# A change to a kernel

A Trainium2 kernel in raw Bass. Each change is traced through the code before it is run; then its result is given, and at the end why.

## The inputs

From the reference program:

~~~python
kernel_name = 'mk_perceiver_d1_seqx_r4_5a2f39'
~~~

The reference program's inputs, by name, type and shape:

~~~text
x: float32 [2, 256, 512]
ctx_2048: float32 [2, 4096, 512]
itok_BxS_0_1023: int32 [2, 256]
L0_xattn_W_kvc: float32 [512, 128]
L0_xattn_W_dq: float32 [512, 192]
L0_xattn_W_uq: float32 [192, 2048]
L0_xattn_W_qr: float32 [192, 1024]
L0_xattn_W_uk: float32 [128, 2048]
L0_xattn_W_kr: float32 [128, 64]
L0_xattn_W_uv: float32 [128, 2048]
L0_xattn_W_o: float32 [2048, 512]
L0_attn_Wq: float32 [512, 1024]
L0_attn_Wk: float32 [512, 512]
L0_attn_Wv: float32 [512, 512]
L0_attn_Wo: float32 [1024, 512]
L0_ffn_w_gate: float32 [1408, 512]
L0_ffn_w_up: float32 [1408, 512]
L0_ffn_w_down: float32 [512, 1408]
L0_ffn_up_reorder_index: int32 [512]
L0_ffn_down_reorder_index: int32 [1408]
~~~

## The kernel

This version passes the check below. Parts that the changes do not touch are left out, as marked.

~~~python
from contextlib import ExitStack
import numpy as np
import concourse.bass as bass
from concourse import mybir
F32 = mybir.dt.float32
BF16 = mybir.dt.bfloat16
I32 = mybir.dt.int32
U32 = mybir.dt.uint32
ALU = mybir.AluOpType
ACT = mybir.ActivationFunctionType
AX = mybir.AxisListType
P = 128
B, S, D = 2, 256, 512
LK = 4096
NT = B * S // P
TPB = S // P
DC = D // P
H, HD, KVC, QC, R = 16, 128, 128, 192, 64
QLO, QHI = P, QC - P
LOOKBACK = 8
WIN = LOOKBACK + 1
GQ = P // H
NG = P // GQ
GK = WIN * GQ
GN = 96
XSCALE = 1.0 / float(np.sqrt(np.float32(HD + R)))
NEG = -1e30
NH, NKV, AD = 16, 8, 64
REP = NH // NKV
SOFTCAP = 50.0
ASCALE = 256.0 ** -0.5
VW = 96
FI = 1408
NB = FI // P
FCH = [(0, 3), (3, 3), (6, 3), (9, 2)]
NCH = len(FCH)
FW = 3 * P
NPC = NB + D // P
FP8_MAX = 448.0
EPS = 1e-5
HG = 4
QUANT = [[(0, 1), (1, 1), (2, 1)], [(3, 1), (4, 1), (5, 2)], [(7, 1), (8, 1), (9, 2)], [(11, 1), (12, 1), (13, 3)]]
class Slot:
    def __init__(self, t, free, done, read):
        self.t, self.free, self.done, self.read = t, free, done, read
class Banks:
    def __init__(self, tensors, done, read):
        self.tensors, self.done, self.read = tensors, done, read
        self.n, self.n_done, self.n_read = 0, [0] * len(tensors), [0] * len(tensors)
        self.slots = {}
    def take(self, key):
        assert key not in self.slots, key
        i = self.n % len(self.tensors)
        self.n += 1
        free = (self.read[i], self.n_read[i])
        self.n_done[i] += 1
        self.n_read[i] += 1
        s = Slot(self.tensors[i], free, (self.done[i], self.n_done[i]), (self.read[i], self.n_read[i]))
        self.slots[key] = s
        return s
class Own:
    def __init__(self, sem):
        self.sem, self.n = sem, 0
    def inc(self, ins):
        self.n += 1
        ins.then_inc(self.sem, 1)
def on_act(kind, i):
    return i % 2 == 0
def chunk(i):
    return FCH[i][0] * P, FCH[i][1] * P
class Arena:
    def __init__(self, nc, at):
        self.nc, self.at = nc, at
    def put(self, name, shape, dt=F32):
        size = int(np.prod(shape[1:])) * (2 if dt == BF16 else 4)
        t = self.nc.alloc_sbuf_tensor_at(name, shape, dt, offset=self.at)
        self.at += (size + 31) // 32 * 32
        return t
def build(nc, a, out):
    with ExitStack() as es:
        T, A, V, G, SP = nc.tensor, nc.scalar, nc.vector, nc.gpsimd, nc.sync
        def sem(name):
            return es.enter_context(nc.semaphore(name))
        banks = Banks([es.enter_context(nc.psum_tensor(f"ps{i}", [P, 512], F32)) for i in range(7)],
                      [sem(f"s_ps_done{i}") for i in range(7)], [sem(f"s_ps_read{i}") for i in range(7)])
        obank = Banks([es.enter_context(nc.psum_tensor("psO", [P, 512], F32))], [sem("s_po_done")], [sem("s_po_read")])
        at, ot_at = banks.slots, obank.slots
        m = Arena(nc, (nc.sbuf_base + 31) // 32 * 32)
        ident, identb = m.put("ident", [P, P]), m.put("identb", [P, P], BF16)
# ... lines 90 to 93 left out
        seg, beg, upos, bstart = (m.put(n, [P, NT]) for n in ("seg", "beg", "upos", "bstart"))
        idxc, idxr, di = m.put("idxc", [P, NT], I32), m.put("idxr", [P, NT], I32), m.put("di", [P, NB], I32)
        wsc = m.put("wsc", [P, 2 * NB + D // P])
        wst = [m.put(f"wst{i}", [P, 6]) for i in range(2)]
        at_rows = m.at
        cg, rt = m.put("cg", [P, WIN * D]), m.put("rt", [P, WIN * 2 * R])
        at_quant = m.at
        wr = [m.put(f"wr{i}", [P, FI]) for i in range(2)]
        wm, wb = m.put("wm", [P, FI], BF16), m.put("wb", [P, FI], BF16)
        at_fold = m.at
        g_lo, g_hi = m.put("g_lo", [P, H * KVC]), m.put("g_hi", [P, H * KVC])
        at_vo = m.at
# ... lines 106 to 113 left out
        kc, kr = m.put("kc", [P, NG * GK + GN - GK]), m.put("kr", [P, NG * GK + GN - GK])
        rtT, kn = m.put("rtT", [P, WIN * P]), m.put("kn", [P, NG * KVC])
# ... lines 116 to 118 left out
        qa, qr, qn, oc = (m.put(n, [P, P * H]) for n in ("qa", "qr", "qn", "oc"))
# ... lines 120 to 143 left out
        qT, kT = m.put("qT", [P, NH * S]), m.put("kT", [P, NKV * S])
# ... lines 145 to 151 left out
        TU = 2
# ... lines 153 to 162 left out
        qrows = nc.dram_tensor("q_rows", (FI, 2 * D), BF16).ap()
        qdown = nc.dram_tensor("q_down", (D, FI), BF16).ap()
        scales = nc.dram_tensor("q_scales", (2 * NB + D // P, P), F32).ap()
        ld = {n: sem("s_ld_" + n) for n in (
            "ident", "segi", "bstart", "pat", "wdq", "x1", "tab", "wkvc", "wkr", "wqr", "wq", "wk", "wv", "wao", "tri", "cg", "rt", "di",
            "qwg", "qwu", "qwd", "wsg", "wsu", "wsd")}
        ld_w = [{n: sem(f"s_ld_{n}{s}") for n in ("uq_lo", "uq_hi", "uk", "uv", "wo")} for s in range(2)]
        ld_wr, ld_wd = [sem(f"s_ld_wr{i}") for i in range(2)], [sem(f"s_ld_wd{i}") for i in range(2)]
        put_wb, put_sc = sem("s_put_wb"), sem("s_put_sc")
        stored = [sem(f"s_stored{u}") for u in range(TU)]
        s_half, s_var, s_rstd, s_hN = sem("s_half"), sem("s_var"), sem("s_rstd"), sem("s_hN")
        s_idx, s_eg, s_zero, s_msk, s_qn = sem("s_idx"), sem("s_eg"), sem("s_zero"), sem("s_msk"), sem("s_qn")
        s_rot, s_exp, s_rec, s_prob, s_qcz = sem("s_rot"), sem("s_exp"), sem("s_rec"), sem("s_prob"), sem("s_qcz")
        s_identb, s_v1, s_srot, s_sn = sem("s_identb"), sem("s_v1"), sem("s_srot"), sem("s_sn")
        s_px, s_tri = sem("s_px"), sem("s_tri")
        s_wtop, s_wmag, s_wout, s_wsc = sem("s_wtop"), sem("s_wmag"), sem("s_wout"), sem("s_wsc")
        s_xtop, s_xscaled, s_xmagic, s_xadded, s_xq = (
            sem(n) for n in ("s_xtop", "s_xscaled", "s_xmagic", "s_xadded", "s_xq"))
        s_gws, s_silu, s_ttop, s_tscaled, s_tmagic, s_tadded, s_tq, s_ot, s_x1 = (
            sem(n) for n in ("s_gws", "s_silu", "s_ttop", "s_tscaled", "s_tmagic", "s_tadded", "s_tq", "s_ot", "s_x1"))
        dve, act = Own(sem("s_dve_own")), Own(sem("s_act_own"))
        def take(key, ring=banks):
            ps = ring.take(key)
            if ps.free[1]:
                T.wait_ge(*ps.free)
            return ps
        def by_hq(buf, h0, n):
            return buf[:].rearrange("p (q h) -> p h q", h=H)[:, h0:h0 + n, :]
        def matmuls(parts):
            for o, terms in parts:
                for n, (l, rh) in enumerate(terms):
                    ins = T.matmul(o, l, rh, start=n == 0, stop=n == len(terms) - 1)
            return ins
        def pe_head_transposes(h):
            s, e, r = h // HG % 2, h % HG * HD, h // HG // 2 + 1
            ps = take(("tr", h))
            for k, o, n in (("uq_lo", 0, P), ("uq_hi", P, QHI), ("uk", QC, P), ("uv", QC + P, P)):
                if h % HG == 0:
                    T.wait_ge(ld_w[s][k], 16 * r)
                ins = T.transpose(ps.t[:, o:o + n], wset[s][k][:, e:e + HD], ident[0:n, 0:n])
            ins.then_inc(ps.done[0], 1)
        def pe_head_fold(h):
            s, e, r = h // HG % 2, h % HG * D, h // HG // 2 + 1
            t = tw[h % 2]
            pg = take(("g", h))
            T.wait_ge(*at["tr", h].read)
            matmuls([(pg.t[:, 0:P], [(t[:, 0:P], t[:, QC:QC + P])]),
                     (pg.t[0:QHI, P:2 * P], [(t[:, P:QC], t[:, QC:QC + P])])]).then_inc(pg.done[0], 1)
            pv = take(("vo", h))
            if h % HG == 0:
                T.wait_ge(ld_w[s]["wo"], 16 * r)
            matmuls([(pv.t[:], [(t[:, QC + P:QC + 2 * P], wset[s]["wo"][:, e:e + D])])]).then_inc(pv.done[0], 1)
        def pe_h_transpose(key, no):
            ps = take(key)
            T.wait_ge(s_hN, no + 1)
            for k in range(DC):
                ins = T.transpose(ps.t[:, k * P:(k + 1) * P], hN[:, k * P:(k + 1) * P], ident[:])
            ins.then_inc(ps.done[0], 1)
        def pe_window_transposes(ti, s):
            for jj in range(3):
                ps = take(("wt", ti, 3 * s + jj))
                for k in range(DC):
                    o = (3 * s + jj) * D + k * P
                    ins = T.transpose(ps.t[:, k * P:(k + 1) * P], cg[:, o:o + P], ident[:])
                ins.then_inc(ps.done[0], 1)
        def pe_key_latents(ti, s):
            ps = take(("kl", ti, s))
            for jj in range(3):
                T.wait_ge(*at["wt", ti, 3 * s + jj].read)
            cb = ct[(3 * ti + s) % 2]
            matmuls([(ps.t[:, 0:3 * P], [(wkvc[:, k * KVC:(k + 1) * KVC], cb[:, k * 3 * P:(k + 1) * 3 * P])
                                         for k in range(DC)])]).then_inc(ps.done[0], 1)
        def pe_output_projection(ti):
            po = take(("xo", ti), obank)
            for n in range(4):
                T.wait_ge(*at["oc", ti, n].read)
            ov = oc[:].rearrange("p (q h) -> p h q", h=H)
            matmuls([(po.t[:], [(ov[:, h, :], vo[:, h * D:(h + 1) * D]) for h in range(H)])]).then_inc(po.done[0], 1)
        def pe_cross(ti):
# ... lines 242 to 279 left out
            for s in range(3):
                ps = take(("kr", ti, s))
                T.wait_ge(*at["kl", ti, s].read)
                matmuls([(ps.t[:, 0:3 * P], [(wkr[:], kc[:, s * 3 * P:(s + 1) * 3 * P])])]).then_inc(ps.done[0], 1)
            for n in range(4):
                ps = take(("qT", ti, n))
                T.wait_ge(s_qn, 2 * ti + n // 2 + 1)
                for i in range(4):
                    ins = T.transpose(ps.t[:, i * P:(i + 1) * P], qn[:, (4 * n + i) * P:(4 * n + i + 1) * P], ident[:])
                ins.then_inc(ps.done[0], 1)
            for n in range(4):
                T.wait_ge(*at["qa", ti, n].read)
                T.wait_ge(*at["qT", ti, n].read)
            for s in range(3):
                T.wait_ge(*at["kr", ti, s].read)
            T.wait_ge(s_msk, ti + 1)
            if ti == 0:
                T.wait_ge(s_eg, 1)
                T.wait_ge(s_zero, 1)
            for n in range(4):
                ps = take(("sc", ti, n))
                matmuls([(ps.t[:, i * GN:(i + 1) * GN],
                          [(eg[:, g * P:(g + 1) * P], msk[:]),
                           (qa[:, g * P:(g + 1) * P], kc[:, g * GK:g * GK + GN]),
                           (qr[:, g * P:(g + 1) * P], kr[:, g * GK:g * GK + GN])])
                         for i, g in enumerate(range(4 * n, 4 * n + 4))]).then_inc(ps.done[0], 1)
                ps = take(("kn", ti, n))
                for i in range(4):
                    g = 4 * n + i
                    ins = T.transpose(ps.t[0:GK, i * P:(i + 1) * P], kc[:, g * GK:(g + 1) * GK], ident[:])
                ins.then_inc(ps.done[0], 1)
            if ti:
                pe_output_projection(ti - 1)
            for n in range(4):
                T.wait_ge(*at["kn", ti, n].read)
            pe_weights_transposed(ti, 0)
            for n in range(4):
# ... lines 317 to 323 left out
        def pe_weights_transposed(ti, n):
            ps = take(("pT", ti, n))
            T.wait_ge(s_prob, 4 * ti + n + 1)
            for i in range(4):
                ins = T.transpose(ps.t[0:GK, i * P:(i + 1) * P], pr[n][:, i * GK:(i + 1) * GK], ident[:])
            ins.then_inc(ps.done[0], 1)
# ... lines 330 to 357 left out
        def pe_att_scores(b, kh):
            q3 = qT[:, kh * REP * S:(kh + 1) * REP * S].rearrange("p (r q) -> p r q", r=REP)
            p0 = take(("s0", b, kh))
            matmuls([(p0.t[:], [(kT[:, kh * S:kh * S + P], qT[:, kh * REP * S:(kh + 1) * REP * S])])]).then_inc(p0.done[0], 1)
            p1 = take(("s1", b, kh))
            matmuls([(p1.t[:, 0:REP * P], [(kT[:, kh * S + P:(kh + 1) * S], q3[:, :, P:S])])]).then_inc(p1.done[0], 1)
        def pe_att_values(b, kh):
            y = take(("y", b, kh))
            T.wait_ge(s_tri, NKV * b + kh + 1)
            x = px[kh % 3]
            va, vb = v1[:, kh * VW:(kh + 1) * VW], v1[:, (NKV + kh) * VW:(NKV + kh + 1) * VW]
            parts = [(y.t[:, r * VW:(r + 1) * VW], [(x[:, r * S:r * S + P], va)]) for r in range(REP)]
            parts += [(y.t[:, (REP + r) * VW:(REP + r + 1) * VW],
                       [(x[:, r * S + P:(r + 1) * S], va), (x[:, REP * S + r * P:REP * S + (r + 1) * P], vb)])
                      for r in range(REP)]
            matmuls(parts).then_inc(y.done[0], 1)
# ... lines 374 to 445 left out
        def tensor_program():
# ... lines 447 to 459 left out
            for step in range(NT // TU):
                pe_ffn(step)
        def copy_out(dst, ps, src):
            A.wait_ge(*ps.done)
            A.activation(dst, src, ACT.Copy).then_inc(ps.read[0], 1)
        def act_cross(ti):
            for m in range(9):
# ... lines 467 to 471 left out
                    ps = at["wt", ti, m]
                    copy_out(cb[:].rearrange("p (k j q) -> p k j q", k=DC, j=3)[:, :, m % 3, :], ps,
                             ps.t[:].rearrange("p (k q) -> p k q", k=DC))
            copy_out(hT[:], at["hT", ti], at["hT", ti].t[:])
            for s in range(3):
                if on_act("rt", s):
                    ps = at["rt", ti, s]
# ... lines 479 to 483 left out
            A.wait_ge(*pq.done)
            A.activation(qc[:, 0:P], pq.t[:, 0:P], ACT.Copy)
            A.activation(qc[0:QHI, P:2 * P], pq.t[0:QHI, P:2 * P], ACT.Copy).then_inc(pq.read[0], 1)
            act_quant(*QUANT[ti][0])
            for key, dst in (("qa", qa), ("qT", qr)):
                for n in range(4):
                    if on_act(key, n):
                        ps = at[key, ti, n]
                        copy_out(by_hq(dst, 4 * n, 4), ps, ps.t[:].rearrange("p (h q) -> p h q", h=4))
            act_quant(*QUANT[ti][1])
            for n in range(4):
                A.wait_ge(*at["sc", ti, n].read)
                A.activation(pr[n][:], pr[n][:], ACT.Exp, scale=XSCALE).then_inc(s_exp, 1)
                if on_act("kn", n):
                    ps = at["kn", ti, n]
                    if ti == 0 and n == 0:
                        A.wait_ge(s_zero, 1)
                    copy_out(kn[0:GK, n * 512:(n + 1) * 512], ps, ps.t[0:GK, :])
            act_quant(*QUANT[ti][2])
            for n in range(4):
                ps = at["pT", ti, n]
                if n >= 2:
                    A.wait_ge(*at["oc", ti, n - 2].done)
                copy_out(pt[n % 2][0:GK, :], ps, ps.t[0:GK, :])
        def act_quant(first, count):
            for p in range(first, min(first + count, NPC)):
                segs, e = (2, 2 * D) if p < NB else (1, FI)
                w, s, n = wr[p % 2], wst[p % 2], e // segs
                A.wait_ge(s_wtop, p + 1)
                if p:
                    A.wait_ge(s_wout, p)
                for k in range(segs):
                    act.inc(A.activation(w[:, k * n:(k + 1) * n], w[:, k * n:(k + 1) * n], ACT.Copy, scale=s[:, 4 + k:5 + k]))
                A.wait_ge(act.sem, act.n)
                A.activation(wm[:, 0:e], w[:, 0:e], ACT.Abs, scale=2.0 ** 20).then_inc(s_wmag, 1)
        def act_project(b, t):
            ps = at["sv", b * TPB + t]
            if b:
                A.wait_ge(*at["y", b - 1, NKV - 1].done)
            copy_out(v1[:, t * (NKV * VW):(t + 1) * (NKV * VW)].rearrange("p (h w) -> p h w", w=VW)[:, :, 0:AD], ps,
                     ps.t[:].rearrange("p (h d) -> p h d", h=NKV))
        def act_project_transposes(b, t):
            i = b * TPB + t
            if b:
                A.wait_ge(*at["s1", b - 1, NKV - 1].done)
            for key, dst, quads in (("skT", kT, 2), ("sqT", qT, 4)):
                for n in range(quads):
                    if on_act(key, n):
                        ps = at[key, i, n]
                        copy_out(dst[:].rearrange("p (h s) -> p h s", s=S)[:, 4 * n:4 * n + 4, t * P:(t + 1) * P], ps,
                                 ps.t[:].rearrange("p (h q) -> p h q", h=4))
# ... lines 535 to 613 left out
        def copy_in(dst, ps, src):
            V.wait_ge(*ps.done)
            V.tensor_copy(dst, src).then_inc(ps.read[0], 1)
        def dve_layer_norm(no, xin, st, hN):
            if no == 0:
                V.wait_ge(ld["x1"], 16)
            dve.inc(V.bn_stats(st[:, 0:6], xin))
            V.wait_ge(dve.sem, dve.n)
            dve.inc(V.bn_aggr(st[:, 6:8], st[:, 0:6]))
            V.wait_ge(dve.sem, dve.n)
            V.tensor_scalar(st[:, 8:9], st[:, 7:8], EPS, None, ALU.add).then_inc(s_var, 1)
            V.wait_ge(s_rstd, no + 1)
            V.tensor_scalar(hN[:], xin, st[:, 6:7], st[:, 9:10], ALU.subtract, ALU.mult).then_inc(s_hN, 1)
# ... lines 627 to 637 left out
        def dve_output_projection(ti):
            xin, po = x1[:, ti * D:(ti + 1) * D], ot_at["xo", ti]
            V.wait_ge(*po.done)
            V.tensor_tensor(xin, po.t[:], xin, ALU.add).then_inc(po.read[0], 1)
# ... lines 642 to 655 left out
        def dve_cross(ti):
            for s in range(4):
# ... lines 658 to 671 left out
                if s:
                    ps = at["kl", ti, s - 1]
                    if ti:
                        V.wait_ge(*at["kn", ti - 1, 3].done)
                    copy_in(kc[:, 0:NG * GK].rearrange("p (g j q) -> p j g q", g=NG, j=WIN)[:, 3 * s - 3:3 * s], ps,
                            ps.t[:, 0:3 * P].rearrange("p (j g q) -> p j g q", j=3, g=NG))
            dve_quant(*QUANT[ti][0])
            if ti == 0:
                V.wait_ge(ld["pat"], 16)
            else:
# ... lines 682 to 688 left out
            if ti == 0:
                V.wait_ge(s_zero, 1)
            V.tensor_tensor(msk[:, 0:GK], mtmp[:, GK:], pat[:, 0:GK], ALU.add).then_inc(s_msk, 1)
            for s in range(3):
# ... lines 693 to 703 left out
                if not on_act("qa", n):
                    ps = at["qa", ti, n]
                    copy_in(by_hq(qa, 4 * n, 4), ps, ps.t[:].rearrange("p (h q) -> p h q", h=4))
            dve_quant(*QUANT[ti][1])
            for s in range(3):
                ps = at["kr", ti, s]
                V.wait_ge(*at["rt", ti, s].read)
# ... lines 711 to 714 left out
                if not on_act("qT", n):
                    ps = at["qT", ti, n]
                    copy_in(by_hq(qr, 4 * n, 4), ps, ps.t[:].rearrange("p (h q) -> p h q", h=4))
            for n in range(4):
                p, s, ps = pr[n], sm[n], at["sc", ti, n]
                sv = ps.t[:, 0:4 * GN].rearrange("p (g k) -> p g k", g=4)[:, :, 0:GK]
                pv = p[:].rearrange("p (g k) -> p g k", g=4)
# ... lines 722 to 724 left out
                dve.inc(V.tensor_reduce(s[:, 0:4], sv, AX.X, ALU.max))
                V.wait_ge(dve.sem, dve.n)
                V.tensor_tensor(pv, sv, s[:, 0:4].unsqueeze(2).to_broadcast([P, 4, GK]), ALU.subtract).then_inc(ps.read[0], 1)
                V.wait_ge(s_exp, 4 * ti + n + 1)
                dve.inc(V.tensor_reduce(s[:, 4:8], pv, AX.X, ALU.add))
                V.wait_ge(dve.sem, dve.n)
                V.reciprocal(s[:, 8:12], s[:, 4:8]).then_inc(s_rec, 1)
                if not on_act("kn", n):
                    ps = at["kn", ti, n]
                    copy_in(kn[0:GK, n * 512:(n + 1) * 512], ps, ps.t[0:GK, :])
            dve_quant(*QUANT[ti][2])
            if ti:
                dve_output_projection(ti - 1)
            for n in range(4):
# ... lines 739 to 741 left out
                copy_in(oc[:, n * 512:(n + 1) * 512], ps, ps.t[:])
        def dve_piece_top(p):
            o, segs = (2 * p, 2) if p < NB else (p + NB, 1)
            w, s = wr[p % 2], wst[p % 2]
            if p < NB:
                V.wait_ge(ld_wr[p % 2], 16 * (p // 2 + 1))
            else:
                V.wait_ge(ld_wd[p % 2], 16 * ((p - NB) // 2 + 1))
            sv = (w[:, 0:2 * D] if segs == 2 else w[:]).rearrange("p (s n) -> p s n", s=segs)
            if p >= 2:
                V.wait_ge(s_wmag, p - 1)
            dve.inc(V.tensor_reduce(s[:, 0:segs], sv, AX.X, ALU.max, apply_absolute_value=True))
            V.wait_ge(dve.sem, dve.n)
            dve.inc(V.reciprocal(s[:, 2:2 + segs], s[:, 0:segs]))
            V.tensor_scalar(wsc[:, o:o + segs], s[:, 0:segs], -1.0 / FP8_MAX, None, ALU.mult).then_inc(s_wsc, 1)
            V.wait_ge(dve.sem, dve.n)
            V.tensor_scalar(s[:, 4:4 + segs], s[:, 2:2 + segs], FP8_MAX, None, ALU.mult).then_inc(s_wtop, 1)
        def dve_piece_out(p):
            e = 2 * D if p < NB else FI
            w = wr[p % 2]
            V.wait_ge(s_wmag, p + 1)
            dve.inc(V.scalar_tensor_tensor(w[:, 0:e], wm[:, 0:e], 1.5 * 2.0 ** 14, w[:, 0:e], ALU.max, ALU.add))
            V.wait_ge(dve.sem, dve.n)
            if p:
                V.wait_ge(put_wb, 16 * p)
            V.scalar_tensor_tensor(wb[:, 0:e], wm[:, 0:e], 1.5 * 2.0 ** 14, w[:, 0:e], ALU.max, ALU.subtract).then_inc(s_wout, 1)
        def dve_quant(first, count):
            for k in range(first, first + count):
                if k:
                    dve_piece_out(k - 1)
                if k < NPC:
                    dve_piece_top(k)
        def dve_magic(y, m, signal):
            dve.inc(V.tensor_scalar(m.bitcast(U32), y.bitcast(U32), 0x7F800000, 0x00400000, ALU.bitwise_and, ALU.bitwise_or))
            V.wait_ge(dve.sem, dve.n)
            V.tensor_scalar(m, m, 1.5 * 2.0 ** -6, 2.0 ** 20, ALU.max, ALU.mult).then_inc(signal, 1)
        def dve_project(b, t):
            i = b * TPB + t
# ... lines 780 to 797 left out
        def dve_project_transposes(b, t):
            i = b * TPB + t
            if b:
                V.wait_ge(*at["s1", b - 1, NKV - 1].done)
            for key, dst, quads in (("skT", kT, 2), ("sqT", qT, 4)):
                for n in range(quads):
                    if not on_act(key, n):
                        ps = at[key, i, n]
                        copy_in(dst[:].rearrange("p (h s) -> p h s", s=S)[:, 4 * n:4 * n + 4, t * P:(t + 1) * P], ps,
                                ps.t[:].rearrange("p (h q) -> p h q", h=4))
# ... lines 808 to 854 left out
        def dve_gate(step, u, i):
            ti, w, n = step * TU + u, ft[u], chunk(i)[1]
            g, t = w["g"][i], w["t"][i]
            V.wait_ge(s_silu, TU * (NCH * step + i) + u + 1)
            V.wait_ge(*at["pu", ti, i].read)
            dve.inc(V.tensor_tensor(t[:, 0:n], t[:, 0:n], g[:, 0:n], ALU.mult))
            V.wait_ge(dve.sem, dve.n)
            dve.inc(V.tensor_reduce(w["tops"][:, i:i + 1], t[:, 0:n], AX.X, ALU.max, apply_absolute_value=True))
        def dve_finish(ti):
            w, po, xin = ft[ti % TU], ot_at["pd", ti], x1[:, ti * D:(ti + 1) * D]
            if ti >= TU:
                V.wait_ge(stored[ti % TU], 16 * (ti // TU))
            if ti == 0:
                V.wait_ge(ld["wsd"], 16)
            V.wait_ge(*po.done)
            V.scalar_tensor_tensor(w["ot"][:], po.t[:], w["ts"][:, 2:3], wsd[:], ALU.mult, ALU.mult).then_inc(po.read[0], 1)
            V.wait_ge(*po.read)
            V.tensor_tensor(w["ot"][:], w["ot"][:], xin, ALU.add).then_inc(s_ot, 1)
# ... lines 873 to 941 left out
        def pool_rstd(no, st):
            G.wait_ge(s_var, no + 1)
            G.tensor_tensor(st[:, 9:10], st[:, 8:9], half[:], ALU.pow).then_inc(s_rstd, 1)
        def pool_gather(ti):
            if ti == 0:
                G.wait_ge(s_idx, 2)
            else:
                G.wait_ge(*at["wt", ti - 1, 8].done)
            G.indirect_dma_start(cg[:], None, a["ctx"].rearrange("b s d -> (b s) d"),
                                 bass.IndirectOffsetOnAxis(ap=idxc[:, ti:ti + 1], axis=0)).then_inc(ld["cg"], 16)
            if ti:
                G.wait_ge(*at["rt", ti - 1, 2].done)
            G.indirect_dma_start(rt[:], None, a["ktab"],
                                 bass.IndirectOffsetOnAxis(ap=idxr[:, ti:ti + 1], axis=0)).then_inc(ld["rt"], 16)
        def pool_rope(ps, dst, ra_, rb_, first, rot, made):
            av = ra_[:].rearrange("p (h d) -> p h d", h=8)
            bv = rb_[:].rearrange("p (h d) -> p h d", h=8)
            G.wait_ge(rot, 2 * first)
            G.wait_ge(*ps.read)
            G.tensor_tensor(dst.rearrange("p (h c d) -> p h c d", h=8, c=2), av.unsqueeze(2).to_broadcast([P, 8, 2, AD]),
                            bv.unsqueeze(2).to_broadcast([P, 8, 2, AD]), ALU.add).then_inc(made, 1)
        def pool_cross(ti):
            pool_rstd(ti, st)
            if ti + 1 < NT:
                pool_gather(ti + 1)
            pool_quant(*QUANT[ti][0])
            for n in range(2):
                if ti:
                    G.wait_ge(*at["qT", ti - 1, 3].done)
                pool_rope(at["qr", ti, n], qn[:, n * 1024:(n + 1) * 1024], ra, rb, 2 * ti + n + 1, s_rot, s_qn)
            pool_quant(*QUANT[ti][1])
            for n in range(4):
                pv = pr[n][:].rearrange("p (g k) -> p g k", g=4)
                G.wait_ge(s_rec, 4 * ti + n + 1)
                G.tensor_tensor(pv, pv, sm[n][:, 8:12].unsqueeze(2).to_broadcast([P, 4, GK]), ALU.mult).then_inc(s_prob, 1)
            pool_quant(*QUANT[ti][2])
        def pool_rows(p):
            if p >= NB:
                return
            if p >= 2:
                G.wait_ge(s_wout, p - 1)
            else:
                G.wait_ge(ld["di"], 16)
            G.indirect_dma_start(wr[p % 2][:, 0:2 * D], None, a["w_gu"],
                                 bass.IndirectOffsetOnAxis(ap=di[:, p:p + 1], axis=0)).then_inc(ld_wr[p % 2], 16)
        def pool_quant(first, count):
            for k in range(first, first + count):
                if k:
                    pool_rows(k + 1)
        def pool_project(b, t):
            i = b * TPB + t
            for n in range(2):
                if i:
                    G.wait_ge(*at["sqT", i - 1, 3].done)
                pool_rope(at["sq", i, n], sn[:, n * 1024:(n + 1) * 1024], sa, sbb, 2 * i + n + 1, s_srot, s_sn)
        def pool_att_mask(b, kh):
            x = px[kh % 3]
            d0 = x[:, 0:REP * S].rearrange("p (r q) -> p r q", r=REP)[:, :, 0:P]
            d1 = x[:, REP * S:].rearrange("p (r q) -> p r q", r=REP)
            G.wait_ge(s_px, NKV * b + kh + 1)
            if b == 0 and kh == 0:
                G.wait_ge(ld["tri"], 16)
            G.tensor_tensor(d0, d0, tri[:].unsqueeze(1).to_broadcast([P, REP, P]), ALU.mult)
            G.tensor_tensor(d1, d1, tri[:].unsqueeze(1).to_broadcast([P, REP, P]), ALU.mult).then_inc(s_tri, 1)
        def pool_self(b):
            pool_rstd(NT + b * TPB, st)
            pool_project(b, 0)
            pool_rstd(NT + b * TPB + 1, st)
            pool_project(b, 1)
            pool_att_mask(b, 0)
            for kh in range(NKV):
                if kh + 1 < NKV:
                    pool_att_mask(b, kh + 1)
        def pool_ffn(step):
            tis = [step * TU + u for u in range(TU)]
            for u, ti in enumerate(tis):
                pool_rstd(2 * NT + ti, ft[u]["st"])
            for u, ti in enumerate(tis):
                w = ft[u]
                G.wait_ge(s_xmagic, ti + 1)
                G.tensor_tensor(w["hN"][:], w["hN"][:], w["xm"][:], ALU.add).then_inc(s_xadded, 1)
            if step == 0:
                G.wait_ge(ld["wsg"], 16)
            for i in range(NCH):
                o, n = chunk(i)
                for u, ti in enumerate(tis):
                    g = ft[u]["g"][i]
                    G.wait_ge(*at["pg", ti, i].read)
                    G.tensor_tensor(g[:, 0:n], g[:, 0:n], wsg[:, o:o + n], ALU.mult).then_inc(s_gws, 1)
            for u, ti in enumerate(tis):
                for i in range(NCH):
                    t, g, n = ft[u]["t"][i], ft[u]["g"][i], chunk(i)[1]
                    G.wait_ge(s_tmagic, NCH * ti + i + 1)
                    G.tensor_tensor(t[:, 0:n], t[:, 0:n], g[:, 0:n], ALU.add).then_inc(s_tadded, 1)
        def gpsimd_program():
# ... lines 1037 to 1039 left out
            G.memset(wqr_hi[:], 0.0)
            G.memset(msk[:], 0.0).then_inc(s_zero, 1)
            G.wait_ge(*at["vo", H - 1].read)
            G.memset(kn[:], 0.0)
            for t in pt:
                G.memset(t[:], 0.0)
            for t in (kc, kr):
                ins = G.memset(t[:, NG * GK:], 0.0)
            ins.then_inc(s_zero, 1)
            pool_rows(0)
            pool_rows(1)
            for ti in range(NT):
                pool_cross(ti)
            G.wait_ge(*ot_at["xo", NT - 1].read)
            v1v = v1[:].rearrange("p (x w) -> p x w", w=VW)
# ... lines 1055 to 1059 left out
            for step in range(NT // TU):
                pool_ffn(step)
        def sp_down(p):
            SP.wait_ge(s_wout, p - 1)
            r = (p - NB) * P
            SP.dma_start(wr[p % 2][:], a["w_down"][r:r + P, :]).then_inc(ld_wd[p % 2], 16)
        def sp_piece(p):
            SP.wait_ge(s_wout, p + 1)
            if p < NB:
                SP.dma_start(qrows[p * P:(p + 1) * P, :], wb[:, 0:2 * D]).then_inc(put_wb, 16)
            else:
                SP.dma_start(qdown[(p - NB) * P:(p - NB + 1) * P, :], wb[:]).then_inc(put_wb, 16)
            if NB <= p + 2 < NPC:
                sp_down(p + 2)
        def sync_program():
            SP.dma_start(ident[:], a["eye"]).then_inc(ld["ident"], 16)
            SP.dma_start(segi[:], a["itok"].rearrange("b (t p) -> p (b t)", p=P)).then_inc(ld["segi"], 16)
            SP.dma_start(bstart[:], a["bstart"]).then_inc(ld["bstart"], 16)
            SP.dma_start(di[:], a["d_idx"].rearrange("(c p) -> p c", p=P)).then_inc(ld["di"], 16)
            for g in range(H // HG):
                s, col = g % 2, g * HG * HD
                for k, src in (("uq_lo", a["W_uq"][0:QLO, col:col + HG * HD]), ("uq_hi", a["W_uq"][QLO:QC, col:col + HG * HD]),
                               ("uk", a["W_uk"][:, col:col + HG * HD]), ("uv", a["W_uv"][:, col:col + HG * HD]),
                               ("wo", a["W_o"][col:col + HG * HD, :].rearrange("(h p) d -> p h d", p=HD))):
                    if g >= 2:
                        SP.wait_ge(*at["vo" if k == "wo" else "tr", HG * (g - 2) + HG - 1].done)
                    w = wset[s][k]
                    SP.dma_start(w[:].rearrange("p (h d) -> p h d", h=HG) if k == "wo" else w[:], src).then_inc(ld_w[s][k], 16)
            SP.dma_start(pat[:], a["pat"]).then_inc(ld["pat"], 16)
            SP.dma_start(wdq[:].rearrange("p (k n) -> p k n", k=DC), a["W_dq"].rearrange("(k p) n -> p k n", p=P)).then_inc(ld["wdq"], 16)
            SP.dma_start(x1[:].rearrange("p (t d) -> p t d", t=NT), a["x"].rearrange("b (t p) d -> p (b t) d", p=P)).then_inc(ld["x1"], 16)
            SP.dma_start(tab[:].rearrange("p (t d) -> p t d", t=NT), a["qtab"].rearrange("(t p) d -> p t d", p=P)).then_inc(ld["tab"], 16)
            SP.dma_start(wkvc[:].rearrange("p (k n) -> p k n", k=DC), a["W_kvc"].rearrange("(k p) n -> p k n", p=P)).then_inc(ld["wkvc"], 16)
            SP.dma_start(wkr[:, 0:R], a["W_kr"]).then_inc(ld["wkr"], 16)
            SP.dma_start(wkr[:, R:R + R // 2], a["W_kr"][:, R // 2:R]).then_inc(ld["wkr"], 16)
            SP.dma_start(wkr[:, R + R // 2:2 * R], a["W_kr"][:, 0:R // 2]).then_inc(ld["wkr"], 16)
            SP.dma_start(wqr_lo[:], a["W_qr"][0:QLO, :]).then_inc(ld["wqr"], 16)
            SP.wait_ge(s_zero, 1)
            SP.dma_start(wqr_hi[0:QHI, :], a["W_qr"][QLO:QC, :]).then_inc(ld["wqr"], 16)
            for p in range(12):
                sp_piece(p)
            SP.wait_ge(*at["wt", NT - 1, 8].done)
            SP.dma_start(wk[:].rearrange("p (k n) -> p k n", k=DC), a["Wk"].rearrange("(k p) n -> p k n", p=P)).then_inc(ld["wk"], 16)
            SP.wait_ge(*at["rt", NT - 1, 2].done)
            SP.dma_start(wv[:].rearrange("p (k n) -> p k n", k=DC), a["Wv"].rearrange("(k p) n -> p k n", p=P)).then_inc(ld["wv"], 16)
            sp_piece(12)
            SP.wait_ge(*at["qa", NT - 1, 3].done)
            SP.dma_start(wao[:].rearrange("p (k n) -> p k n", k=8), a["Wo"].rearrange("(k p) n -> p k n", p=P)).then_inc(ld["wao"], 16)
            sp_piece(13)
            sp_piece(14)
            SP.wait_ge(put_wb, 16 * NPC)
            SP.dma_start(wq[:].rearrange("p (k n) -> p k n", k=DC), a["Wq"].rearrange("(k p) n -> p k n", p=P)).then_inc(ld["wq"], 16)
            SP.wait_ge(s_wsc, NPC)
            SP.dma_start(scales.rearrange("c p -> p c"), wsc[:]).then_inc(put_sc, 16)
            SP.wait_ge(*ot_at["xo", NT - 1].read)
            SP.dma_start(tri[:], a["tri"]).then_inc(ld["tri"], 16)
            for k in range(DC):
                SP.dma_start_transpose(qwg[:, k * FI:(k + 1) * FI], qrows[:, k * P:(k + 1) * P]).then_inc(ld["qwg"], 16)
            for k in range(DC):
                SP.dma_start_transpose(qwu[:, k * FI:(k + 1) * FI], qrows[:, D + k * P:D + (k + 1) * P]).then_inc(ld["qwu"], 16)
            for k in range(NB):
                SP.dma_start_transpose(qwd[:, k * D:(k + 1) * D], qdown[:, k * P:(k + 1) * P]).then_inc(ld["qwd"], 16)
            SP.wait_ge(put_sc, 16)
            sv = scales[0:2 * NB, :].rearrange("(c g) p -> g c p", g=2)
            SP.dma_start(wsg[:].rearrange("p (c q) -> p c q", c=NB), sv[0:1].to_broadcast([P, NB, P])).then_inc(ld["wsg"], 16)
            SP.dma_start(wsu[:].rearrange("p (c q) -> p c q", c=NB), sv[1:2].to_broadcast([P, NB, P])).then_inc(ld["wsu"], 16)
            SP.dma_start(wsd[:], scales[2 * NB:, :].rearrange("c p -> (c p)").unsqueeze(0).to_broadcast([P, D])).then_inc(ld["wsd"], 16)
            for ti in range(NT):
                SP.wait_ge(s_ot, ti + 1)
                SP.dma_start(out.rearrange("b s d -> (b s) d")[ti * P:(ti + 1) * P, :], ft[ti % TU]["ot"][:]).then_inc(stored[ti % TU], 16)
            for u in range(TU):
                SP.wait_ge(stored[u], 16 * (NT // TU))
# ... lines 1132 to 1146 left out
    place = np.broadcast_to(np.arange(GK) // GQ, (P, GK))
# ... lines 1148 to 1156 left out
NAMES = {
# ... lines 1158 to 1164 left out
def kernel(**inputs):
# ... lines 1166 to 1171 left out
    a = {k[3:]: nc.dram_tensor(k, v.shape, mybir.dt.from_np(v.dtype), kind="ExternalInput").ap()
         for k, v in arrays.items()}
    out = nc.dram_tensor("out_0", (B, S, D), F32, kind="ExternalOutput").ap()
# ... lines 1175 to 1178 left out
~~~

## The check

Each version is built for the chip and then run in the instruction-level simulator with its race detector on. The run must end, and the outputs must be finite and agree with the reference within bounds. A version can fail by a data race, a semaphore race, a deadlock, NaN or inf, wrong values, a read of memory that it has not written, or a refusal by the build. The simulator fills memory that was never written with NaN and refuses most reads of bytes that still belong to an earlier tile.

## Change 1, to the kernel above

~~~diff
--- before.py
+++ after.py
@@ -39,7 +39,7 @@
 FP8_MAX = 448.0
 EPS = 1e-5
 HG = 4
-QUANT = [[(0, 1), (1, 1), (2, 1)], [(3, 1), (4, 1), (5, 2)], [(7, 1), (8, 1), (9, 2)], [(11, 1), (12, 1), (13, 3)]]
+QSTEPS = [[1, 1, 1, 1, 1, 1, 0, 0, 0, 0, 0]] + [[1, 1, 1, 0, 1, 1, 1, 1, 1, 0, 5]] * 2 + [[1, 1, 1, 0, 1, 1, 1, 1, 1, 0, 6]]
 class Slot:
     def __init__(self, t, free, done, read):
         self.t, self.free, self.done, self.read = t, free, done, read
@@ -66,6 +66,11 @@
         ins.then_inc(self.sem, 1)
 def on_act(kind, i):
     return i % 2 == 0
+def qsteps(ti, place):
+    first = sum(map(sum, QSTEPS[:ti])) + sum(QSTEPS[ti][:place])
+    return range(first, first + QSTEPS[ti][place])
+def qtops(ti, place):
+    return [(j + 2) // 3 for j in qsteps(ti, place) if (j == 0 or j % 3 == 1) and (j + 2) // 3 < NPC]
 def chunk(i):
     return FCH[i][0] * P, FCH[i][1] * P
 class Arena:
@@ -94,12 +99,12 @@
         seg, beg, upos, bstart = (m.put(n, [P, NT]) for n in ("seg", "beg", "upos", "bstart"))
         idxc, idxr, di = m.put("idxc", [P, NT], I32), m.put("idxr", [P, NT], I32), m.put("di", [P, NB], I32)
         wsc = m.put("wsc", [P, 2 * NB + D // P])
-        wst = [m.put(f"wst{i}", [P, 6]) for i in range(2)]
+        wst = [m.put(f"wst{i}", [P, 6]) for i in range(3)]
         at_rows = m.at
         cg, rt = m.put("cg", [P, WIN * D]), m.put("rt", [P, WIN * 2 * R])
         at_quant = m.at
-        wr = [m.put(f"wr{i}", [P, FI]) for i in range(2)]
-        wm, wb = m.put("wm", [P, FI], BF16), m.put("wb", [P, FI], BF16)
+        wr = [m.put(f"wr{i}", [P, FI]) for i in range(3)]
+        wm = [m.put(f"wm{i}", [P, FI], BF16) for i in range(2)]
         at_fold = m.at
         g_lo, g_hi = m.put("g_lo", [P, H * KVC]), m.put("g_hi", [P, H * KVC])
         at_vo = m.at
@@ -167,7 +172,7 @@
             "ident", "segi", "bstart", "pat", "wdq", "x1", "tab", "wkvc", "wkr", "wqr", "wq", "wk", "wv", "wao", "tri", "cg", "rt", "di",
             "qwg", "qwu", "qwd", "wsg", "wsu", "wsd")}
         ld_w = [{n: sem(f"s_ld_{n}{s}") for n in ("uq_lo", "uq_hi", "uk", "uv", "wo")} for s in range(2)]
-        ld_wr, ld_wd = [sem(f"s_ld_wr{i}") for i in range(2)], [sem(f"s_ld_wd{i}") for i in range(2)]
+        ld_wr, ld_wd = [sem(f"s_ld_wr{i}") for i in range(3)], [sem(f"s_ld_wd{i}") for i in range(3)]
         put_wb, put_sc = sem("s_put_wb"), sem("s_put_sc")
         stored = [sem(f"s_stored{u}") for u in range(TU)]
         s_half, s_var, s_rstd, s_hN = sem("s_half"), sem("s_var"), sem("s_rstd"), sem("s_hN")
@@ -175,7 +180,7 @@
         s_rot, s_exp, s_rec, s_prob, s_qcz = sem("s_rot"), sem("s_exp"), sem("s_rec"), sem("s_prob"), sem("s_qcz")
         s_identb, s_v1, s_srot, s_sn = sem("s_identb"), sem("s_v1"), sem("s_srot"), sem("s_sn")
         s_px, s_tri = sem("s_px"), sem("s_tri")
-        s_wtop, s_wmag, s_wout, s_wsc = sem("s_wtop"), sem("s_wmag"), sem("s_wout"), sem("s_wsc")
+        s_wtop, s_wmag, s_wadd, s_wout, s_wsc = (sem(n) for n in ("s_wtop", "s_wmag", "s_wadd", "s_wout", "s_wsc"))
         s_xtop, s_xscaled, s_xmagic, s_xadded, s_xq = (
             sem(n) for n in ("s_xtop", "s_xscaled", "s_xmagic", "s_xadded", "s_xq"))
         s_gws, s_silu, s_ttop, s_tscaled, s_tmagic, s_tadded, s_tq, s_ot, s_x1 = (
@@ -288,6 +293,12 @@
                     ins = T.transpose(ps.t[:, i * P:(i + 1) * P], qn[:, (4 * n + i) * P:(4 * n + i + 1) * P], ident[:])
                 ins.then_inc(ps.done[0], 1)
             for n in range(4):
+                ps = take(("kn", ti, n))
+                for i in range(4):
+                    g = 4 * n + i
+                    ins = T.transpose(ps.t[0:GK, i * P:(i + 1) * P], kc[:, g * GK:(g + 1) * GK], ident[:])
+                ins.then_inc(ps.done[0], 1)
+            for n in range(4):
                 T.wait_ge(*at["qa", ti, n].read)
                 T.wait_ge(*at["qT", ti, n].read)
             for s in range(3):
@@ -303,11 +314,6 @@
                            (qa[:, g * P:(g + 1) * P], kc[:, g * GK:g * GK + GN]),
                            (qr[:, g * P:(g + 1) * P], kr[:, g * GK:g * GK + GN])])
                          for i, g in enumerate(range(4 * n, 4 * n + 4))]).then_inc(ps.done[0], 1)
-                ps = take(("kn", ti, n))
-                for i in range(4):
-                    g = 4 * n + i
-                    ins = T.transpose(ps.t[0:GK, i * P:(i + 1) * P], kc[:, g * GK:(g + 1) * GK], ident[:])
-                ins.then_inc(ps.done[0], 1)
             if ti:
                 pe_output_projection(ti - 1)
             for n in range(4):
@@ -472,6 +478,8 @@
                     ps = at["wt", ti, m]
                     copy_out(cb[:].rearrange("p (k j q) -> p k j q", k=DC, j=3)[:, :, m % 3, :], ps,
                              ps.t[:].rearrange("p (k q) -> p k q", k=DC))
+                if m % 3 == 2 and m > 2:
+                    act_quant(qtops(ti, m // 3 - 1))
             copy_out(hT[:], at["hT", ti], at["hT", ti].t[:])
             for s in range(3):
                 if on_act("rt", s):
@@ -484,38 +492,42 @@
             A.wait_ge(*pq.done)
             A.activation(qc[:, 0:P], pq.t[:, 0:P], ACT.Copy)
             A.activation(qc[0:QHI, P:2 * P], pq.t[0:QHI, P:2 * P], ACT.Copy).then_inc(pq.read[0], 1)
-            act_quant(*QUANT[ti][0])
-            for key, dst in (("qa", qa), ("qT", qr)):
-                for n in range(4):
-                    if on_act(key, n):
-                        ps = at[key, ti, n]
-                        copy_out(by_hq(dst, 4 * n, 4), ps, ps.t[:].rearrange("p (h q) -> p h q", h=4))
-            act_quant(*QUANT[ti][1])
+            act_quant(qtops(ti, 2) + qtops(ti, 3))
+            for n in (0, 2):
+                ps = at["qa", ti, n]
+                copy_out(by_hq(qa, 4 * n, 4), ps, ps.t[:].rearrange("p (h q) -> p h q", h=4))
+            act_quant(qtops(ti, 4))
+            for n in (0, 2):
+                ps = at["qT", ti, n]
+                copy_out(by_hq(qr, 4 * n, 4), ps, ps.t[:].rearrange("p (h q) -> p h q", h=4))
+            if ti == 0:
+                A.wait_ge(s_zero, 1)
+            for n in (0, 2):
+                ps = at["kn", ti, n]
+                copy_out(kn[0:GK, n * 512:(n + 1) * 512], ps, ps.t[0:GK, :])
+            act_quant(qtops(ti, 5))
             for n in range(4):
                 A.wait_ge(*at["sc", ti, n].read)
                 A.activation(pr[n][:], pr[n][:], ACT.Exp, scale=XSCALE).then_inc(s_exp, 1)
-                if on_act("kn", n):
-                    ps = at["kn", ti, n]
-                    if ti == 0 and n == 0:
-                        A.wait_ge(s_zero, 1)
-                    copy_out(kn[0:GK, n * 512:(n + 1) * 512], ps, ps.t[0:GK, :])
-            act_quant(*QUANT[ti][2])
+                if n:
+                    act_quant(qtops(ti, 5 + n))
+            act_quant(qtops(ti, 9) + qtops(ti, 10))
             for n in range(4):
                 ps = at["pT", ti, n]
                 if n >= 2:
                     A.wait_ge(*at["oc", ti, n - 2].done)
                 copy_out(pt[n % 2][0:GK, :], ps, ps.t[0:GK, :])
-        def act_quant(first, count):
-            for p in range(first, min(first + count, NPC)):
+        def act_quant(pieces):
+            for p in pieces:
                 segs, e = (2, 2 * D) if p < NB else (1, FI)
-                w, s, n = wr[p % 2], wst[p % 2], e // segs
+                w, s, n = wr[p % 3], wst[p % 3], e // segs
                 A.wait_ge(s_wtop, p + 1)
-                if p:
-                    A.wait_ge(s_wout, p)
                 for k in range(segs):
                     act.inc(A.activation(w[:, k * n:(k + 1) * n], w[:, k * n:(k + 1) * n], ACT.Copy, scale=s[:, 4 + k:5 + k]))
+                if p >= 2:
+                    A.wait_ge(put_wb, 16 * (p - 1))
                 A.wait_ge(act.sem, act.n)
-                A.activation(wm[:, 0:e], w[:, 0:e], ACT.Abs, scale=2.0 ** 20).then_inc(s_wmag, 1)
+                A.activation(wm[p % 2][:, 0:e], w[:, 0:e], ACT.Abs, scale=2.0 ** 20).then_inc(s_wmag, 1)
         def act_project(b, t):
             ps = at["sv", b * TPB + t]
             if b:
@@ -675,7 +687,7 @@
                         V.wait_ge(*at["kn", ti - 1, 3].done)
                     copy_in(kc[:, 0:NG * GK].rearrange("p (g j q) -> p j g q", g=NG, j=WIN)[:, 3 * s - 3:3 * s], ps,
                             ps.t[:, 0:3 * P].rearrange("p (j g q) -> p j g q", j=3, g=NG))
-            dve_quant(*QUANT[ti][0])
+                dve_quant(ti, s)
             if ti == 0:
                 V.wait_ge(ld["pat"], 16)
             else:
@@ -704,7 +716,7 @@
                 if not on_act("qa", n):
                     ps = at["qa", ti, n]
                     copy_in(by_hq(qa, 4 * n, 4), ps, ps.t[:].rearrange("p (h q) -> p h q", h=4))
-            dve_quant(*QUANT[ti][1])
+                    dve_quant(ti, 4 + n // 2)
             for s in range(3):
                 ps = at["kr", ti, s]
                 V.wait_ge(*at["rt", ti, s].read)
@@ -715,6 +727,9 @@
                 if not on_act("qT", n):
                     ps = at["qT", ti, n]
                     copy_in(by_hq(qr, 4 * n, 4), ps, ps.t[:].rearrange("p (h q) -> p h q", h=4))
+            for n in (1, 3):
+                ps = at["kn", ti, n]
+                copy_in(kn[0:GK, n * 512:(n + 1) * 512], ps, ps.t[0:GK, :])
             for n in range(4):
                 p, s, ps = pr[n], sm[n], at["sc", ti, n]
                 sv = ps.t[:, 0:4 * GN].rearrange("p (g k) -> p g k", g=4)[:, :, 0:GK]
@@ -725,14 +740,12 @@
                 dve.inc(V.tensor_reduce(s[:, 0:4], sv, AX.X, ALU.max))
                 V.wait_ge(dve.sem, dve.n)
                 V.tensor_tensor(pv, sv, s[:, 0:4].unsqueeze(2).to_broadcast([P, 4, GK]), ALU.subtract).then_inc(ps.read[0], 1)
+                dve_quant(ti, 6 + n)
                 V.wait_ge(s_exp, 4 * ti + n + 1)
                 dve.inc(V.tensor_reduce(s[:, 4:8], pv, AX.X, ALU.add))
                 V.wait_ge(dve.sem, dve.n)
                 V.reciprocal(s[:, 8:12], s[:, 4:8]).then_inc(s_rec, 1)
-                if not on_act("kn", n):
-                    ps = at["kn", ti, n]
-                    copy_in(kn[0:GK, n * 512:(n + 1) * 512], ps, ps.t[0:GK, :])
-            dve_quant(*QUANT[ti][2])
+            dve_quant(ti, 10)
             if ti:
                 dve_output_projection(ti - 1)
             for n in range(4):
@@ -742,35 +755,40 @@
                 copy_in(oc[:, n * 512:(n + 1) * 512], ps, ps.t[:])
         def dve_piece_top(p):
             o, segs = (2 * p, 2) if p < NB else (p + NB, 1)
-            w, s = wr[p % 2], wst[p % 2]
+            w, s = wr[p % 3], wst[p % 3]
             if p < NB:
-                V.wait_ge(ld_wr[p % 2], 16 * (p // 2 + 1))
+                V.wait_ge(ld_wr[p % 3], 16 * (p // 3 + 1))
             else:
-                V.wait_ge(ld_wd[p % 2], 16 * ((p - NB) // 2 + 1))
+                V.wait_ge(ld_wd[p % 3], 16 * ((p - NB) // 3 + 1))
             sv = (w[:, 0:2 * D] if segs == 2 else w[:]).rearrange("p (s n) -> p s n", s=segs)
-            if p >= 2:
-                V.wait_ge(s_wmag, p - 1)
+            if p >= 3:
+                V.wait_ge(s_wmag, p - 2)
             dve.inc(V.tensor_reduce(s[:, 0:segs], sv, AX.X, ALU.max, apply_absolute_value=True))
             V.wait_ge(dve.sem, dve.n)
             dve.inc(V.reciprocal(s[:, 2:2 + segs], s[:, 0:segs]))
             V.tensor_scalar(wsc[:, o:o + segs], s[:, 0:segs], -1.0 / FP8_MAX, None, ALU.mult).then_inc(s_wsc, 1)
             V.wait_ge(dve.sem, dve.n)
             V.tensor_scalar(s[:, 4:4 + segs], s[:, 2:2 + segs], FP8_MAX, None, ALU.mult).then_inc(s_wtop, 1)
+        def dve_piece_round(p):
+            e = 2 * D if p < NB else FI
+            w, x = wr[p % 3][:, 0:e], wm[p % 2][:, 0:e]
+            V.wait_ge(s_wmag, p + 1)
+            V.scalar_tensor_tensor(w, x, 1.5 * 2.0 ** 14, w, ALU.max, ALU.add).then_inc(s_wadd, 1)
         def dve_piece_out(p):
             e = 2 * D if p < NB else FI
-            w = wr[p % 2]
-            V.wait_ge(s_wmag, p + 1)
-            dve.inc(V.scalar_tensor_tensor(w[:, 0:e], wm[:, 0:e], 1.5 * 2.0 ** 14, w[:, 0:e], ALU.max, ALU.add))
-            V.wait_ge(dve.sem, dve.n)
-            if p:
-                V.wait_ge(put_wb, 16 * p)
-            V.scalar_tensor_tensor(wb[:, 0:e], wm[:, 0:e], 1.5 * 2.0 ** 14, w[:, 0:e], ALU.max, ALU.subtract).then_inc(s_wout, 1)
-        def dve_quant(first, count):
-            for k in range(first, first + count):
-                if k:
-                    dve_piece_out(k - 1)
-                if k < NPC:
-                    dve_piece_top(k)
+            w, x = wr[p % 3][:, 0:e], wm[p % 2][:, 0:e]
+            V.wait_ge(s_wadd, p + 1)
+            V.scalar_tensor_tensor(x, x, 1.5 * 2.0 ** 14, w, ALU.max, ALU.subtract).then_inc(s_wout, 1)
+        def dve_quant(ti, place):
+            for j in qsteps(ti, place):
+                if j == 0:
+                    dve_piece_top(0)
+                elif j % 3 == 1 and (j + 2) // 3 < NPC:
+                    dve_piece_top((j + 2) // 3)
+                elif j % 3 == 2:
+                    dve_piece_round((j - 1) // 3)
+                elif j % 3 == 0:
+                    dve_piece_out((j - 1) // 3)
         def dve_magic(y, m, signal):
             dve.inc(V.tensor_scalar(m.bitcast(U32), y.bitcast(U32), 0x7F800000, 0x00400000, ALU.bitwise_and, ALU.bitwise_or))
             V.wait_ge(dve.sem, dve.n)
@@ -964,30 +982,31 @@
             pool_rstd(ti, st)
             if ti + 1 < NT:
                 pool_gather(ti + 1)
-            pool_quant(*QUANT[ti][0])
+            for place in range(4):
+                pool_quant(ti, place)
             for n in range(2):
                 if ti:
                     G.wait_ge(*at["qT", ti - 1, 3].done)
                 pool_rope(at["qr", ti, n], qn[:, n * 1024:(n + 1) * 1024], ra, rb, 2 * ti + n + 1, s_rot, s_qn)
-            pool_quant(*QUANT[ti][1])
+            pool_quant(ti, 4)
+            pool_quant(ti, 5)
             for n in range(4):
                 pv = pr[n][:].rearrange("p (g k) -> p g k", g=4)
                 G.wait_ge(s_rec, 4 * ti + n + 1)
                 G.tensor_tensor(pv, pv, sm[n][:, 8:12].unsqueeze(2).to_broadcast([P, 4, GK]), ALU.mult).then_inc(s_prob, 1)
-            pool_quant(*QUANT[ti][2])
+            for place in range(6, 11):
+                pool_quant(ti, place)
         def pool_rows(p):
-            if p >= NB:
-                return
-            if p >= 2:
-                G.wait_ge(s_wout, p - 1)
+            if p >= 3:
+                G.wait_ge(s_wout, p - 2)
             else:
                 G.wait_ge(ld["di"], 16)
-            G.indirect_dma_start(wr[p % 2][:, 0:2 * D], None, a["w_gu"],
-                                 bass.IndirectOffsetOnAxis(ap=di[:, p:p + 1], axis=0)).then_inc(ld_wr[p % 2], 16)
-        def pool_quant(first, count):
-            for k in range(first, first + count):
-                if k:
-                    pool_rows(k + 1)
+            G.indirect_dma_start(wr[p % 3][:, 0:2 * D], None, a["w_gu"],
+                                 bass.IndirectOffsetOnAxis(ap=di[:, p:p + 1], axis=0)).then_inc(ld_wr[p % 3], 16)
+        def pool_quant(ti, place):
+            for j in qsteps(ti, place):
+                if j and j % 3 == 0 and j // 3 + 2 < NB:
+                    pool_rows(j // 3 + 2)
         def pool_project(b, t):
             i = b * TPB + t
             for n in range(2):
@@ -1048,6 +1067,7 @@
             ins.then_inc(s_zero, 1)
             pool_rows(0)
             pool_rows(1)
+            pool_rows(2)
             for ti in range(NT):
                 pool_cross(ti)
             G.wait_ge(*ot_at["xo", NT - 1].read)
@@ -1060,17 +1080,17 @@
             for step in range(NT // TU):
                 pool_ffn(step)
         def sp_down(p):
-            SP.wait_ge(s_wout, p - 1)
+            SP.wait_ge(s_wout, p - 2)
             r = (p - NB) * P
-            SP.dma_start(wr[p % 2][:], a["w_down"][r:r + P, :]).then_inc(ld_wd[p % 2], 16)
+            SP.dma_start(wr[p % 3][:], a["w_down"][r:r + P, :]).then_inc(ld_wd[p % 3], 16)
         def sp_piece(p):
             SP.wait_ge(s_wout, p + 1)
             if p < NB:
-                SP.dma_start(qrows[p * P:(p + 1) * P, :], wb[:, 0:2 * D]).then_inc(put_wb, 16)
+                SP.dma_start(qrows[p * P:(p + 1) * P, :], wm[p % 2][:, 0:2 * D]).then_inc(put_wb, 16)
             else:
-                SP.dma_start(qdown[(p - NB) * P:(p - NB + 1) * P, :], wb[:]).then_inc(put_wb, 16)
-            if NB <= p + 2 < NPC:
-                sp_down(p + 2)
+                SP.dma_start(qdown[(p - NB) * P:(p - NB + 1) * P, :], wm[p % 2][:]).then_inc(put_wb, 16)
+            if NB <= p + 3 < NPC:
+                sp_down(p + 3)
         def sync_program():
             SP.dma_start(ident[:], a["eye"]).then_inc(ld["ident"], 16)
             SP.dma_start(segi[:], a["itok"].rearrange("b (t p) -> p (b t)", p=P)).then_inc(ld["segi"], 16)
~~~

### Trace

1. The hunks in order.
 - `QUANT` becomes `QSTEPS`, with helpers `qsteps` and `qtops`.
 - `wst` goes 2→3, `wr` 2→3, `wm` becomes two buffers, and `wb` goes. `ld_wr` and `ld_wd` go 2→3, and `s_wadd` is new.
 - PE: the `kn` transposes move ahead of the scores.
 - ACT: `act_quant` takes a list and is called at more places. `kn` copies move before the exps. The wait on `s_wout` goes, and a wait on `put_wb` comes in.
 - DVE: `dve_quant(ti, place)` is spread out, `kn` copies move, and the round and out steps are split.
 - Pool: `pool_rows` is three deep.
 - SP: stores read `wm[p % 2]`, and `sp_down` runs three ahead.

2. Count of steps. The rows sum to 6, 13, 13 and 14, so j runs 0..45. Top(k+1) is j=3k+1, round(k) is 3k+2, out(k) is 3k+3. NPC is 15, so out(14) is j=45, and j=43 gives top 15, which is skipped. DVE visits places 0-3, 4 and 5 (n=1,3), 6-9 and 10. ACT visits 0 and 1 (m=5,8), 2+3, 4, 5, 6-8 and 9+10. Pool visits 0-10. Every step is reached once, in the same order.

3. Does the `wr` ring hold? Rows(p) waits `s_wout >= p - 2`, which is out(p-3), the last reader of that slot. Rows 3 is issued at j=3, rows 10 at j=24. Load targets `16 * (p // 3 + 1)`: p=0,3,6,9 on slot 0 give 16,32,48,64. For `ld_wd`, p=11 and 14 share slot 2 with targets 16 and 32, and 12 and 13 have 16 each. `sp_piece(8..11)` issues downs 11..14. One load per slot is in flight at a time, so these waits are sound.

4. Does `wst` reuse hold? Top(p) waits `s_wmag >= p - 2`, so mag(p-3) is finished, after ACT waited for its scaled passes. It holds.

5. Do round and out order on DVE? Round signals `s_wadd`, and out waits `s_wadd >= p + 1` before reading `w` and rewriting `x`. The semaphore covers the same-engine dependence that the Trainium skill's VectorE page says needs one. Out writes `wm` in place elementwise with the same bf16 type that `wb` had. Closed.

6. The moved `kn`. PE has waited every `kl` read before `kr`, so `kc` is complete. The banks go kr0-2, qT0-3, kn0-3, sc0-3 round seven: kn3 reuses qT0's bank, sc0 reuses qT1's. Readers drain these before asking for sc, in DVE order qa, kr, qT, kn. No cycle appears.
 The wait `V.wait_ge(*at["kn", ti - 1, 3].done)` before rewriting `kc` used to cover the sc matmuls, which now come later. DVE also consumes sc of ti-1 before reaching ti, though its exact wait lies in the left-out lines 722-724; the PSUM read there needs sc done. The zeroing of `kn` precedes Pool's rope, whose `s_qn` gates qT and so the `kn` transposes on PE.

7. Is there a deadlock in the quant chain? At ti=0, round(0) at place 2 waits mag(0), which ACT does after m=5, and that needs top(0) from place 0. Round(1) at place 5 waits mag(1), done at m=8. At ti=1 mag(3) waits `put_wb >= 32`, needing out(1) at place 0 (j=6), earlier. At ti=2, top(11) (j=31) needs `sp_piece(8)`, released by out(8) at j=27. At ti=3, mag(14) waits 208, needing store 12, which SP issues after waits on wt and rt of the last ti, both past. Progress holds.

8. Space: `wr`+`wm`+`wb` go from 16896 to 22528 bytes, and `wst` adds 32. The total cannot be formed because the other allocations are left out.

9. The stores and `put_wb`. Before, out(p) waited `put_wb >= 16 * p`, so store p could not be issued before stores 0..p-1 had landed: one in flight. Now the only consumer in the loop is ACT:
 `if p >= 2: A.wait_ge(put_wb, 16 * (p - 1))`
 SP issues store p after `SP.wait_ge(s_wout, p + 1)` alone. Question: can store p-1 be in flight together with store p-2 while ACT waits for 16(p-1)?
 Out(p-1) follows mag(p-1), which requires stores 0..p-3. Nothing on that path requires store p-2. So only an unrelated order between mag(p) and out(p-1) could save the wait.

10. Testing that by trip.
 - p=2: top(2) is j=4 at ti=0 place 4, and ACT does mag(2) there, before its qT copies and exps. Out(1) is j=6, ti=1 place 0, after DVE has waited those exps. Ordered, so the wait for 16 sees only store 0.
 - p=4: top(4) is j=10, ti=1 place 5. ACT does mag(4) before exp 0. Out(3) is j=12, place 7, after DVE's wait on exp 0. Ordered again.
 - p=3: mag(3) is at m=8, ahead of ACT's `qc` copy. Out(2) is at place 4, after a `qa` copy. The link through PE is in left-out lines.
 - p=5: top(5) is j=13 at ti=1 place 8. ACT does mag(5) at `act_quant(qtops(ti, 5 + n))` with n=3, after exp 3. Place 10 holds j=14..18. DVE reaches it after exp 3, runs round(4) (needs `s_wmag` 5, mag(4)) and out(4) at j=15. Neither waits for mag(5).

11. Following p=5. ACT waits `put_wb >= 64`, meaning stores 0..3. Store 3 was released by out(3) at place 7, and nothing has waited for it: mag(4) asked only for 48. Out(4) makes `s_wout` 5, and SP issues store 4 on the same semaphore. Stores 3 and 4 can therefore both be in flight while the wait for 64 is pending. Each supplies its 16 in parts; 48 plus some parts of each reaches 64 with store 3 unfinished.
 Does the common SP queue order them? The Trainium skill's DMA page says completion is not FIFO per issuing engine, and that two DMAs in flight sharing one semaphore can let an intermediate wait pass early. So no.

12. Consequence: ACT's Abs then writes `wm[5 % 2]` = `wm[1]`, the buffer store 3 may still be reading. The early-satisfied wait is the cause and the overwrite follows. p=6 repeats it: top(6), round(5) and out(5) all sit in place 10, so store 5 can be in flight with store 4 against the wait for 80. p=14 does likewise with stores 12 and 13 against 208.

13. Other `put_wb` wait: `SP.wait_ge(put_wb, 16 * NPC)` is the full total and is sound. The stores target disjoint DRAM rows.

14. Weighing. Ring indices, step counts, moved transposes and progress all close. The one fault followed to an end is step 11: a wait at an intermediate count that increments of two unordered stores can meet, first at p=5. The data overlap on `wm` comes only through that wait, so the semaphore race ranks first. Remaining doubt is whether the detector takes stores of one queue as ordered. The forecast is a semaphore race on `put_wb`.

Verdict before the run: it fails with a semaphore race (chance of passing: 27 in 100).

### Result

The version failed with a semaphore race.

~~~text
SemaphoreRace: SP (I-4950) increments semaphore 156:s_put_wb from 64 to 80 and is not ordered after Activation (I-2811)'s wait for it >= 64, which can be met by SP (I-4948) (incremented it to 64) and also by this update: on hardware the wait may pass after either.
~~~

## Trying a fix

Step 11 found it: Activation I-2811 is `mag(5)` waiting for 64, SP I-4948 is store 3 and I-4950 store 4, both on `s_put_wb`. One semaphore per `wm` buffer also mends p=6 and p=14, and still lets two stores overlap.

~~~diff
--- before.py
+++ after.py
@@ -174,5 +174,5 @@
         ld_w = [{n: sem(f"s_ld_{n}{s}") for n in ("uq_lo", "uq_hi", "uk", "uv", "wo")} for s in range(2)]
         ld_wr, ld_wd = [sem(f"s_ld_wr{i}") for i in range(3)], [sem(f"s_ld_wd{i}") for i in range(3)]
-        put_wb, put_sc = sem("s_put_wb"), sem("s_put_sc")
+        put_wb, put_sc = [sem(f"s_put_wb{i}") for i in range(2)], sem("s_put_sc")
         stored = [sem(f"s_stored{u}") for u in range(TU)]
         s_half, s_var, s_rstd, s_hN = sem("s_half"), sem("s_var"), sem("s_rstd"), sem("s_hN")
@@ -526,5 +526,5 @@
                     act.inc(A.activation(w[:, k * n:(k + 1) * n], w[:, k * n:(k + 1) * n], ACT.Copy, scale=s[:, 4 + k:5 + k]))
                 if p >= 2:
-                    A.wait_ge(put_wb, 16 * (p - 1))
+                    A.wait_ge(put_wb[p % 2], 16 * (p // 2))
                 A.wait_ge(act.sem, act.n)
                 A.activation(wm[p % 2][:, 0:e], w[:, 0:e], ACT.Abs, scale=2.0 ** 20).then_inc(s_wmag, 1)
@@ -1087,7 +1087,7 @@
             SP.wait_ge(s_wout, p + 1)
             if p < NB:
-                SP.dma_start(qrows[p * P:(p + 1) * P, :], wm[p % 2][:, 0:2 * D]).then_inc(put_wb, 16)
+                SP.dma_start(qrows[p * P:(p + 1) * P, :], wm[p % 2][:, 0:2 * D]).then_inc(put_wb[p % 2], 16)
             else:
-                SP.dma_start(qdown[(p - NB) * P:(p - NB + 1) * P, :], wm[p % 2][:]).then_inc(put_wb, 16)
+                SP.dma_start(qdown[(p - NB) * P:(p - NB + 1) * P, :], wm[p % 2][:]).then_inc(put_wb[p % 2], 16)
             if NB <= p + 3 < NPC:
                 sp_down(p + 3)
@@ -1128,5 +1128,6 @@
             sp_piece(13)
             sp_piece(14)
-            SP.wait_ge(put_wb, 16 * NPC)
+            for i in range(2):
+                SP.wait_ge(put_wb[i], 16 * ((NPC + 1 - i) // 2))
             SP.dma_start(wq[:].rearrange("p (k n) -> p k n", k=DC), a["Wq"].rearrange("(k p) n -> p k n", p=P)).then_inc(ld["wq"], 16)
             SP.wait_ge(s_wsc, NPC)
~~~

Store p follows `out(p)`, hence `mag(p)` and its wait, so each wait of `16 * (p // 2)` can count only earlier stores of its own buffer. The final targets are 128 and 112, for eight and seven stores. One semaphore more is needed, and a left-out use of `put_wb` would break the build. A race in the moved `kn` work may have been hidden; a pass is still likelier. Chance of passing: 80 in 100.

The patched version passed the check.

The run confirms that the message is gone and that the split `put_wb` builds with one semaphore more. The patched version was not run on a chip. The patch cures the fault: each wait now covers the stores of its own buffer, and stores of different buffers may still overlap. It gives up no part of the change. It also mends p=10, where top(10), round(9) and out(9) share place 10, and p=13, where out(12) at place 8 does not wait for mag(13); no run tested either alone.

## Why change 1 failed

The rule that decides the case: a wait for an intermediate count of DMA increments is safe against a further increment only if that increment is ordered after the wait, or after the increments that the wait counts. The Trainium skill's DMA page gives the ground: two DMAs in flight on one semaphore can pass a wait early.

Before the change, `V.wait_ge(put_wb, 16 * p)` in `dve_piece_out` held back `s_wout`, so one store at most was in flight. On a chip, `wm[1]` could be overwritten while store 3 still reads it (not run).

The trace in hindsight. The forecast was right, and step 11 decided it. The result settles step 14's doubt: the checker does not take the increments of two stores on SP's queue as ordered.

Step 12's further cases, p=6 and p=14, are not named by the message, and the step's list leaves out p=10, where stores 8 and 9 can meet the wait for 144 in the same way. It also leaves out p=13: ACT does `mag(13)` after exp 1, and DVE reaches `out(12)` at place 8 before its wait on exp 2, so by the printed lines stores 11 and 12 can meet the wait for 192. Whether `out(p-1)` follows `mag(p)` at p=7 and p=12 rests on left-out lines. The patched version covers all of these with the same two semaphores. Step 6 on the sc wait and step 10 at p=3 rested on left-out lines, and step 8 formed no total.

To carry over. When a staging buffer is doubled and a wait that kept one DMA in flight is dropped, check for each intermediate wait on the shared completion semaphore whether the next DMA's increment must follow that wait or the increments that it counts. One semaphore per buffer gives that order here.
